# A change to a kernel

A Trainium2 kernel in raw Bass. Each change is traced through the code before it is run; then its result is given, and at the end why.

## The inputs

From the reference program:

~~~python
kernel_name = 'mk_seq_postln_d1_jaxref_r8_1f2560'
_drawn_inputs = setup_inputs
def setup_inputs(seed: int=0):
    np.random.seed(seed)
    _w = jnp.asarray
    def _L0_attn_setup():
        import jax, jax.numpy as jnp
        import numpy as np
        import math
        NUM_HEADS = 16
        key = jax.random.key(seed)
        ks = jax.random.split(key, 5)
        B, S, D = (2, 256, 256)
        scale = 1.0 / math.sqrt(D)
        return {'x': jax.random.normal(ks[0], (B, S, D), dtype=jnp.float32), 'Wq': jax.random.normal(ks[1], (D, D), dtype=jnp.float32) * scale, 'Wk': jax.random.normal(ks[2], (D, D), dtype=jnp.float32) * scale, 'Wv': jax.random.normal(ks[3], (D, D), dtype=jnp.float32) * scale, 'Wp': jax.random.normal(ks[4], (D, D), dtype=jnp.float32) * scale}
    _L0_attn_in = _L0_attn_setup()
    def _L0_ffn_setup():
        import jax, jax.numpy as jnp
        import numpy as np
        H, I, E, K = (256, 96, 8, 2)
        NUM_LOADED = 8
        key = jax.random.key(seed)
        ks = jax.random.split(key, 5)
        scale = 0.02
        return {'hidden_states': jax.random.normal(ks[0], (2, 128, H), dtype=jnp.float32), 'router_w': jax.random.normal(ks[1], (E, H), dtype=jnp.float32) * scale, 'gate_w': jax.random.normal(ks[2], (E, I, H), dtype=jnp.float32) * scale, 'up_w': jax.random.normal(ks[3], (E, I, H), dtype=jnp.float32) * scale, 'down_w': jax.random.normal(ks[4], (E, H, I), dtype=jnp.float32) * scale}
    _L0_ffn_in = _L0_ffn_setup()
    _d = {'L0_attn_x': _L0_attn_in['x'], 'L0_attn_Wq': _L0_attn_in['Wq'], 'L0_attn_Wk': _L0_attn_in['Wk'], 'L0_attn_Wv': _L0_attn_in['Wv'], 'L0_attn_Wp': _L0_attn_in['Wp'], 'L0_ffn_router_w': _L0_ffn_in['router_w'], 'L0_ffn_gate_w': _L0_ffn_in['gate_w'], 'L0_ffn_up_w': _L0_ffn_in['up_w'], 'L0_ffn_down_w': _L0_ffn_in['down_w']}
    _x0 = _d['L0_attn_x']
    _d['L0_attn_x'] = jax.random.normal(jax.random.fold_in(jax.random.key(seed), 1), (2, 512, 256), dtype=_x0.dtype)
    del _x0
    return _d
def setup_inputs(seed=0):
    import zlib
    import numpy as np
    out = dict(_drawn_inputs(seed))
    spreads = {}
    factors = {'L0_ffn_router_w': 8.0,
     'L0_ffn_gate_w': 7.777,
     'L0_ffn_up_w': 7.713,
     'L0_ffn_down_w': 7.692}
    for name, (base, spread) in spreads.items():
        noise = np.random.default_rng([zlib.crc32(name.encode()), seed]).standard_normal(out[name].shape)
        drawn = base * np.exp(spread * noise) if base else spread * noise
        out[name] = jnp.asarray(drawn.astype(out[name].dtype))
    for name, factor in factors.items():
        out[name] = (out[name] * factor).astype(out[name].dtype)
    return out
~~~

## The kernel

This version passes the check below. Parts that the changes do not touch are left out, as marked.

~~~python
from contextlib import ExitStack
import concourse.bass as bass
from concourse import mybir
F32 = mybir.dt.float32
F32R = mybir.dt.float32r
BF16 = mybir.dt.bfloat16
U32 = mybir.dt.uint32
ALU = mybir.AluOpType
ACT = mybir.ActivationFunctionType
AX = mybir.AxisListType
P = 128
B, S, D = 2, 512, 256
H, HD = 16, 16
KC = D // P
NT = S // P
QH = 4
NQ = H // QH
G = B * NQ
E, I = 8, 96
EI = E * I
FC = EI // P
EPS = 1e-5
SCALE = HD ** -0.5
MASKED = -1e30
STACK = 4 * HD
MAXROW = 96
SLOTS = 3
SEG = [0, 512, 896, 1152]
PTW = 1280
VW = 32
UNITS1 = [(3, [h]) for h in range(4)] + [(2, [h]) for h in range(4)] + [(1, [0, 1]), (1, [2, 3]), (0, [0, 1, 2, 3])]
UNITS2 = [(3 - t, hs) for t, hs in UNITS1]
NU = len(UNITS1)
CONSTS = 7 + 2 * SLOTS
CONSTS_ALL = CONSTS + E + 7
MASK_AFTER = [4, 8, 10, 11]
LEAD = NU + 5
def chain(b):
    return [("OTR", b, 0), ("OTR", b, 1), ("Y", b, 0), ("Y", b, 1), ("LN1", b, 0), ("XT", b, 0), ("XT", b, 1),
            ("RL", b, 0), ("RT", b, 0), ("RC", b, 0)]
def make_plan():
    plan = [("PROJ", 0, n) for n in range(4)] + [("V", 0, n) for n in range(4)]
    second = [("PROJ", 1, n) for n in range(4)] + [("V", 1, n) for n in range(4)]
    links = []
    for s in range(G * NU + LEAD):
        if s < G * NU:
            plan.append(("S1", s // NU, s % NU))
        if s >= 2 and second:
            plan.append(second.pop(0))
        if s >= NU and s % NU == 0 and s <= G * NU:
            plan.append(("NM", s // NU - 1, 0))
        if s >= LEAD:
            g, u = divmod(s - LEAD, NU)
            plan.append(("S2", g, u))
            if g >= 1 and u in (2, 4, 6, 8):
                plan.append(("PV", g - 1, u // 2 - 1))
            if g >= 1 and u == 9:
                plan.append(("OC", g - 1, 0))
            if g >= 1 and u == 10:
                plan.append(("OT", g - 1, 0))
                if g == NQ:
                    links = chain(0)
            if links and u % 2 and u < 10:
                plan.append(links.pop(0))
            if g in (1, 2, 3) and u in (1, 3, 5, 7):
                plan.append(("GH", 0, 4 * (g - 1) + u // 2))
    plan += links
    links = chain(1)
    plan += [("PV", G - 1, j) for j in range(NT)] + [("OC", G - 1, 0), ("GU", 0, 0), ("OT", G - 1, 0)]
    n_links = {1: 2, 2: 3, 3: 0, 4: 3, 5: 1, 6: 0, 7: 1}
    for n in range(1, B * FC + 3):
        if n < B * FC:
            plan.append(("GU", n // FC, n % FC))
        for _ in range(n_links.get(n, 0)):
            plan.append(links.pop(0))
        if n - 1 < B * FC:
            plan.append(("CB", (n - 1) // FC, (n - 1) % FC))
        if 0 <= n - 2 < B * FC:
            plan.append(("DN", (n - 2) // FC, (n - 2) % FC))
            if (n - 2) % FC == FC - 1:
                plan.append(("LN2", (n - 2) // FC, 0))
    assert not links
    return plan
PLAN = make_plan()
MISC = {s: n for n, s in enumerate([s for s in PLAN if s[0] in ("OT", "OTR", "Y", "XT", "RL", "RT", "RC")])}
PROJ_BANK = {s: n for n, s in enumerate([s for s in PLAN if s[0] in ("PROJ", "V")])}
def layer_kernel(nc, xT_d, x_d, wqkv_d, wp_d, wr_d, wgu_d, wd_d, out_d):
    with ExitStack() as ctx:
        def sb(name, shape, dt=F32):
            return ctx.enter_context(nc.sbuf_tensor(name, shape, dt))
        def sem(name):
            return ctx.enter_context(nc.semaphore(name))
# ... lines 93 to 95 left out
        gu_raw = early[:, 0:KC * 2 * EI].rearrange("p (k n) -> p k n", k=KC)
        wp = sb("wp", [P, KC, D])
        wd_raw = sb("wd_raw", [P, FC, D])
# ... lines 99 to 102 left out
        gu_hi = qk[0][:, 0:3].rearrange("p a k n -> p (a k n)").rearrange("p (k n) -> p k n", k=KC)
        gu_lo = qk[1][:, 0:3].rearrange("p a k n -> p (a k n)").rearrange("p (k n) -> p k n", k=KC)
# ... lines 105 to 107 left out
        h_hl = flat[0][:, 0:3 * 2 * S].rearrange("p (r a n) -> p r a n", r=3, a=2)
        wd_hl = flat[2][:, 0:2 * FC * D].rearrange("p (a c n) -> p a c n", a=2, c=FC)
        pt = sb("pt", [P, 2, QH, PTW])
        temps = pt[:, 0].rearrange("p h n -> p (h n)")
        silu_g = temps[:, 0:2 * S].rearrange("p (r n) -> p r n", r=2)
        gated = temps[:, 2 * S:4 * S].rearrange("p (r n) -> p r n", r=2)
        hidden = temps[:, 4 * S:6 * S].rearrange("p (r n) -> p r n", r=2)
        ot = sb("ot", [P, 2, S])
        attn = sb("attn", [P, NT, D])
        attnT = sb("attnT", [P, KC, S])
        x1T = sb("x1T", [P, 2, B, KC, S], F32R)
        mx = sb("mx", [P, 2, NT, QH])
        nm = [sb("nm_hi", [QH, S], F32R), sb("nm_lo", [QH, S], F32R)]
        rden = sb("rden", [P, 2, NT, QH])
        stats = sb("stats", [P, 2 * B * NT, 6])
        mv = sb("mv", [P, 2 * B * NT, 2])
        std = sb("std", [P, 2 * B * NT])
        rstd = sb("rstd", [P, 2 * B * NT])
        lgT = sb("lgT", [2 * E, S])
        lg2 = sb("lg2", [P, NT, E])
# ... lines 128 to 138 left out
        ident = sb("ident", [P, P])
        identb = sb("identb", [P, P], BF16)
        maskb = sb("maskb", [P, P], BF16)
        spread = attnT[0:2 * E].rearrange("p k n -> p (k n)")[:, 0:EI]
        spread_r = sb("spread_r", [2 * E, EI], F32R)
        iota_e = sb("iota_e", [P, E])
        eps = sb("eps", [P, 1])
        bank = [ctx.enter_context(nc.psum_tensor(f"bank{n}", [P, 512], F32)) for n in range(8)]
        s1_bank, s2_bank, pv_bank, nm_bank, misc = bank[0:3], bank[3:5], bank[5], bank[6], bank[7]
        proj_bank = bank[3:7]
        ffn_bank, coef_bank, y_bank = bank[0:3], bank[6], bank[3:5]
        def gate_bank(n):
            return ffn_bank[2 * n % 3]
        def up_bank(n):
            return ffn_bank[(2 * n + 1) % 3]
        ld_xT = [sem(f"ld_xT{b}") for b in range(B)]
        ld_wp, ld_x, ld_wr, ld_gu, ld_wd = (sem(n) for n in ("ld_wp", "ld_x", "ld_wr", "ld_gu", "ld_wd"))
        ld_w = [sem(f"ld_w{n}") for n in "qkv"]
        consts = sem("consts")
        pool_own = sem("pool_own")
# ... lines 159 to 165 left out
        nm_t = sem("nm_t")
        nm_hi = sem("nm_hi_done")
        nm_lo = sem("nm_lo_done")
# ... lines 169 to 172 left out
        pv = sem("pv")
        ot_copied = sem("ot_copied")
        m_full = sem("m_full")
        m_read = sem("m_read")
        dve_own = sem("dve_own")
        attn_done = sem("attn_done")
        attnT_done = sem("attnT_done")
        stat_done = sem("stat_done")
        std_done = sem("std_done")
        ln_done = sem("ln_done")
        x1T_hi = sem("x1T_hi")
        x1T_done = sem("x1T_done")
# ... lines 185 to 189 left out
        gu_hi_done = sem("gu_hi_done")
        gu_split = sem("gu_split")
        wd_split = sem("wd_split")
# ... lines 193 to 197 left out
        hid = sem("hid")
        hid_hi = sem("hid_hi")
        hid_lo = sem("hid_lo")
        down = sem("down")
        y_read = sem("y_read")
        stored = sem("stored")
        block = ctx.enter_context(nc.Block())
        @block.sync
        def _(sp):
            sp.dma_start(xT[:, :, 0:S], xT_d[:, :, 0:S]).then_inc(ld_xT[0], 16)
            sp.dma_start(wqkv[:, 0], wqkv_d[:, 0]).then_inc(ld_w[0], 16)
            sp.dma_start(wqkv[:, 2], wqkv_d[:, 2]).then_inc(ld_w[2], 16)
            def fill(g):
                b, c, r = g // NQ, g % NQ // 2, 64 * (g % 2)
                sp.wait_ge(qk_lo, 4 * b + 2 * c + 2)
                sp.wait_ge(qk_hi, 4 * b + 2 * c + 2)
                if g >= SLOTS:
                    sp.wait_ge(s2, NU * (g - SLOTS + 1))
                for side, parts in ((0, (0, 1, 0, 1)), (1, (2, 2, 3, 3))):
                    for n, part in enumerate(parts):
                        sp.dma_start(stacks[HD * n:HD * n + HD, g % SLOTS, side, :, :].bitcast(F32),
                                     qk[b][r:r + 64, part, c, :].bitcast(F32)).then_inc(filled[g % SLOTS], 16)
            fill(0)
            sp.dma_start(xT[:, :, S:2 * S], xT_d[:, :, S:2 * S]).then_inc(ld_xT[1], 16)
            fill(1)
            fill(2)
            sp.dma_start(x[:, :, :], x_d).then_inc(ld_x, 16)
            sp.dma_start(wp[:, :, :], wp_d).then_inc(ld_wp, 16)
            sp.dma_start(wr_raw[:, :, :], wr_d).then_inc(ld_wr, 16)
            sp.dma_start(wd_raw[:, :, :], wd_d).then_inc(ld_wd, 16)
            for step, g, u in PLAN:
                if step == "NM":
                    sp.wait_ge(nm_hi, g + 1)
                    sp.wait_ge(nm_lo, g + 1)
                    for n in range(2):
                        sp.dma_start(stacks[MAXROW + n:MAXROW + n + 1, g % SLOTS, 1, :, :].bitcast(F32),
                                     nm[n][:, :].bitcast(F32)).then_inc(nm_in, 16)
                    if g == 0:
                        sp.wait_ge(proj, len(PROJ_BANK))
                        sp.dma_start(gu_raw, wgu_d).then_inc(ld_gu, 16)
                if step == "S2" and u == NU - 1 and g + SLOTS < G:
                    fill(g + SLOTS)
                if step == "LN2":
                    sp.wait_ge(ln_done, 2 + g + 1)
                    sp.dma_start(out_d[:, g * NT:(g + 1) * NT, :], x[:, g * NT:(g + 1) * NT, :]).then_inc(stored, 16)
            sp.wait_ge(stored, 16 * B)
        @block.gpsimd
        def _(pool):
            made = 0
            def make(ins):
                nonlocal made
                made += 1
                ins.then_inc(consts, 1)
                pool.wait_ge(consts, made)
            make(nc.gpsimd.memset(ident[:, :], 0.0))
            make(nc.gpsimd.affine_select(out=ident[:, :], in_=ident[:, :], compare_op=ALU.not_equal, fill=1.0, base=0,
# ... lines 254 to 261 left out
            make(nc.gpsimd.memset(vv[:, :, :, HD:HD + 1], 1.0))
            make(nc.gpsimd.memset(vv[:, :, :, HD + 1:VW], 0.0))
            assert made == CONSTS
            make(nc.gpsimd.memset(eps[:, :], EPS))
            for e in range(E):
                make(nc.gpsimd.memset(iota_e[:, e:e + 1], float(e)))
            make(nc.gpsimd.memset(spread[:, :], 0.0))
# ... lines 269 to 272 left out
            make(nc.gpsimd.tensor_copy(spread_r[:, :], spread[:, :]))
            pool.wait_ge(ld_wr, 16)
            make(nc.gpsimd.tensor_copy(wr[:, :, 0:E], wr_raw[:, :, :]))
            make(nc.gpsimd.tensor_tensor(wr[:, :, E:2 * E], wr_raw[:, :, :], wr[:, :, 0:E].bitcast(F32), ALU.subtract))
            assert made == CONSTS_ALL
            own = 0
            pieces = [(k, slice(n * 256, n * 256 + 256)) for k in range(KC) for n in range(6)]
            for step, g, u in PLAN:
                if step == "S2" and u + 1 in MASK_AFTER:
                    j = MASK_AFTER.index(u + 1)
                    pool.wait_ge(exp_done, NU * g + u + 1)
                    v = pt[:, g % 2, :, SEG[j]:SEG[j] + P]
                    nc.gpsimd.affine_select(out=v, in_=v, compare_op=ALU.is_ge, fill=0.0, base=0,
                                            pattern=[[0, QH], [1, P]], channel_multiplier=-1).then_inc(masked, 1)
                    if g == 5 and j == 0:
                        for n in range(SLOTS):
                            pool.wait_ge(filled[n], 128 * ((G - 1 - n) // SLOTS + 1))
                    if g >= 5:
                        for k, cols in pieces[4 * (g - 5) + j:4 * (g - 5) + j + 1]:
                            n = 4 * (g - 5) + j
                            pool.wait_ge(gu_hi_done, n + 1)
                            nc.gpsimd.tensor_tensor(gu_lo[:, k, cols], gu_raw[:, k, cols], gu_hi[:, k, cols].bitcast(F32),
                                                    ALU.subtract).then_inc(gu_split, 1)
                    if g >= 6 and j >= 1:
                        c = 3 * (g - 6) + j - 1
                        if c == 0:
                            pool.wait_ge(ld_wd, 16)
                        nc.gpsimd.tensor_copy(wd_hl[:, 0, c, :], wd_raw[:, c, :]).then_inc(pool_own, 1)
                        own += 1
                        pool.wait_ge(pool_own, own)
                        nc.gpsimd.tensor_tensor(wd_hl[:, 1, c, :], wd_raw[:, c, :], wd_hl[:, 0, c, :].bitcast(F32),
                                                ALU.subtract).then_inc(wd_split, 1)
                if step == "CB":
                    n = FC * g + u
                    pool.wait_ge(hid_hi, n + 1)
                    if n >= 3:
                        pool.wait_ge(down, n - 2)
                    nc.gpsimd.tensor_tensor(h_hl[:, n % 3, 1, :], hidden[:, n % 2, :], h_hl[:, n % 3, 0, :].bitcast(F32),
                                            ALU.subtract).then_inc(hid_lo, 1)
        @block.scalar
        def _(act):
            act.dma_start(wqkv[:, 1], wqkv_d[:, 1]).then_inc(ld_w[1], 16)
            for step, g, u in PLAN:
                if step == "PROJ":
                    act.wait_ge(proj, PROJ_BANK[step, g, u] + 1)
                    nc.scalar.copy(qk[g][:, 2 * (u % 2), u // 2, :], proj_bank[PROJ_BANK[step, g, u] % 4][:, :]).then_inc(qk_hi, 1)
                elif step == "V":
                    act.wait_ge(proj, PROJ_BANK[step, g, u] + 1)
                    nc.scalar.copy(vv[:, g * NT + u, :, 0:HD],
                                   proj_bank[PROJ_BANK[step, g, u] % 4][:, 0:D].rearrange("p (h d) -> p h d", h=H)).then_inc(v_done, 1)
                elif step == "GH":
                    if u == 0:
                        act.wait_ge(ld_gu, 16)
                        act.wait_ge(filled[0], 256)
                        act.wait_ge(filled[1], 128)
                        act.wait_ge(filled[2], 128)
                    k, cols = u // 6, slice(u % 6 * 256, u % 6 * 256 + 256)
                    nc.scalar.copy(gu_hi[:, k, cols], gu_raw[:, k, cols]).then_inc(gu_hi_done, 1)
                elif step == "NM":
                    act.wait_ge(nm_t, g + 1)
                    if g >= 1:
                        act.wait_ge(nm_in, 32 * g)
                    nc.scalar.mul(nm[0][:, :], nm_bank[0:QH, :], -1.0).then_inc(nm_hi, 1)
                elif step == "S2":
                    j, heads = UNITS2[u]
                    w = S - P * j
                    n = NU * g + u
                    act.wait_ge(s2, n + 1)
                    if g >= 2 and u == 0:
                        act.wait_ge(pv, NT * (g - 1))
                    nc.scalar.activation(pt[:, g % 2, heads[0]:heads[-1] + 1, SEG[j]:SEG[j] + w],
                                         s2_bank[n % 2][:, 0:w * len(heads)].rearrange("p (h n) -> p h n", h=len(heads)),
                                         ACT.Exp, scale=SCALE).then_inc(exp_done, 1)
                elif step == "OC":
                    act.wait_ge(pv, NT * (g + 1))
                    if g >= 2:
                        act.wait_ge(m_full, MISC["OT", g - 2, 0] + 1)
                    nc.scalar.copy(ot[:, g % 2, :], pv_bank[:, :]).then_inc(ot_copied, 1)
                elif step == "OTR":
                    act.wait_ge(m_full, MISC[step, g, u] + 1)
                    if g == 0 and u == 0:
                        act.wait_ge(consts, CONSTS_ALL)
                    nc.scalar.copy(attnT[:, u, :], misc[:, :]).then_inc(m_read, 1)
                elif step == "LN1":
                    act.wait_ge(stat_done, NT * (g + 1))
                    act.wait_ge(consts, CONSTS_ALL)
                    nc.scalar.activation(std[:, NT * g:NT * g + NT], mv[:, NT * g:NT * g + NT, 1], ACT.Sqrt,
                                         bias=eps[:, :]).then_inc(std_done, 1)
                elif step == "LN2":
                    n = NT * (B + g)
                    act.wait_ge(stat_done, n + NT)
                    nc.scalar.activation(std[:, n:n + NT], mv[:, n:n + NT, 1], ACT.Sqrt, bias=eps[:, :]).then_inc(std_done, 1)
                elif step == "XT":
                    act.wait_ge(m_full, MISC[step, g, u] + 1)
                    nc.scalar.copy(x1T[:, 0, g, u, :], misc[:, :]).then_inc(x1T_hi, 1)
                elif step == "RL":
                    act.wait_ge(m_full, MISC[step, g, u] + 1)
                    nc.scalar.copy(lgT[:, :], misc[0:2 * E, :]).then_inc(m_read, 1)
                elif step == "RT":
                    act.wait_ge(gap_done, g + 1)
                    nc.scalar.activation(th[:, :], gap[:, :], ACT.Tanh, scale=0.5).then_inc(th_done, 1)
                elif step == "GU":
                    n = FC * g + u
                    act.wait_ge(gate, n + 1)
                    if n == 0:
                        act.wait_ge(pv, NT * G)
                    if n >= 2:
                        act.wait_ge(gated_done, n - 1)
                    nc.scalar.activation(silu_g[:, n % 2, :], gate_bank(n)[:, :], ACT.Silu).then_inc(silu_done, 1)
                    if n == B * FC - 1:
                        nc.scalar.preload_act_table(ACT.Sqrt)
                elif step == "CB":
                    n = FC * g + u
                    act.wait_ge(hid, n + 1)
                    if n >= 3:
                        act.wait_ge(down, n - 2)
                    nc.scalar.copy(h_hl[:, n % 3, 0, :], hidden[:, n % 2, :]).then_inc(hid_hi, 1)
        @block.vector
        def _(dve):
            own = 0
            def then(ins):
                nonlocal own
                own += 1
                ins.then_inc(dve_own, 1)
                dve.wait_ge(dve_own, own)
            def norm_stats(n):
                then(nc.vector.bn_stats(stats[:, n, :], x[:, n % (B * NT), :]))
                nc.vector.bn_aggr(mv[:, n, :], stats[:, n, :]).then_inc(stat_done, 1)
            def norm_apply(first, count):
                dve.wait_ge(std_done, first // NT + 1)
                then(nc.vector.reciprocal(rstd[:, first:first + NT], std[:, first:first + NT]))
                for n in range(first, first + NT):
                    t = n % (B * NT)
                    last = nc.vector.tensor_scalar(x[:, t, :], x[:, t, :], mv[:, n, 0:1], rstd[:, n:n + 1],
                                                   ALU.subtract, ALU.mult)
                last.then_inc(ln_done, 1)
            for step, g, u in PLAN:
                if step == "PROJ":
# ... lines 411 to 413 left out
                    nc.vector.tensor_tensor(qk[g][:, side + 1, u // 2, :], proj_bank[n % 4][:, :],
                                            qk[g][:, side, u // 2, :].bitcast(F32), ALU.subtract).then_inc(qk_lo, 1)
                elif step == "S1":
                    t, heads = UNITS1[u]
                    w = P * (t + 1)
                    n = NU * g + u
                    dve.wait_ge(s1, n + 1)
                    nc.vector.tensor_reduce(mx[:, g % 2, t, heads[0]:heads[-1] + 1],
                                            s1_bank[n % 3][:, 0:w * len(heads)].rearrange("p (h n) -> p h n", h=len(heads)),
                                            AX.X, ALU.max).then_inc(s1_read, 1)
                elif step == "NM":
                    dve.wait_ge(nm_hi, g + 1)
                    nc.vector.scalar_tensor_tensor(out=nm[1][:, :], in0=nm_bank[0:QH, :], scalar=-1.0,
                                                   in1=nm[0][:, :].bitcast(F32), op0=ALU.mult,
                                                   op1=ALU.subtract).then_inc(nm_lo, 1)
                elif step == "OT":
                    m = misc[:, :].rearrange("p (t h c) -> p t h c", t=NT, h=QH)
# ... lines 431 to 433 left out
                    then(nc.vector.reciprocal(rden[:, g % 2], m[:, :, :, HD]))
                    q = g % NQ
                    o = attn[:, :, q * 64:q * 64 + 64].rearrange("p t (h d) -> p t h d", h=QH)
                    for t in range(NT):
                        last = nc.vector.tensor_tensor(o[:, t], m[:, t, :, 0:HD],
                                                       rden[:, g % 2, t, :].unsqueeze(2).to_broadcast([P, QH, HD]), ALU.mult)
                        if t < NT - 1:
                            continue
                        last.then_inc(attn_done, 1)
                    dve.wait_ge(attn_done, g + 1)
                    nc.vector.engine_nop().then_inc(m_read, 1) if False else dve.sem_inc(m_read, 1)
                elif step == "Y":
                    dve.wait_ge(m_full, MISC[step, g, u] + 1)
                    if g == 0 and u == 0:
                        dve.wait_ge(ld_x, 16)
                    t = g * NT + 2 * u
                    own_x = x[:, t:t + 2, :].rearrange("p t n -> p (t n)")
                    nc.vector.tensor_tensor(own_x, misc[:, :], own_x, ALU.add).then_inc(m_read, 1)
                    dve.wait_ge(m_read, MISC[step, g, u] + 1)
                    norm_stats(t)
                    norm_stats(t + 1)
                elif step == "LN1":
                    norm_apply(NT * g, NT)
                elif step == "LN2":
                    dve.wait_ge(down, FC * (g + 1))
                    for u2 in range(2):
                        t = g * NT + 2 * u2
                        own_x = x[:, t:t + 2, :].rearrange("p t n -> p (t n)")
                        nc.vector.tensor_tensor(own_x, y_bank[u2][:, :], own_x, ALU.add).then_inc(y_read, 1)
                        dve.wait_ge(y_read, 2 * g + u2 + 1)
                        norm_stats(B * NT + t)
                        norm_stats(B * NT + t + 1)
                    norm_apply(NT * (B + g), NT)
                elif step == "XT":
                    dve.wait_ge(x1T_hi, KC * g + u + 1)
                    nc.vector.tensor_tensor(x1T[:, 1, g, u, :], misc[:, :], x1T[:, 0, g, u, :].bitcast(F32),
                                            ALU.subtract).then_inc(x1T_done, 1)
                    dve.wait_ge(x1T_done, KC * g + u + 1)
                    dve.sem_inc(m_read, 1)
                elif step == "RT":
                    m = misc[:, 0:NT * 2 * E].rearrange("p (t n) -> p t n", t=NT)
                    dve.wait_ge(m_full, MISC[step, g, u] + 1)
                    then(nc.vector.tensor_copy(lg2[:, :, :], m[:, :, E:2 * E]))
                    nc.vector.tensor_tensor(lg[:, :, :], m[:, :, 0:E], lg2[:, :, :], ALU.add).then_inc(m_read, 1)
                    dve.wait_ge(m_read, MISC[step, g, u] + 1)
                    for t in range(NT):
                        last = nc.vector.max(top[:, t, :], lg[:, t, :])
# ... lines 481 to 499 left out
                    nc.vector.tensor_tensor(coefhl[:, :, E:2 * E], coef[:, :, :], coefhl[:, :, 0:E],
                                            ALU.subtract).then_inc(coef_done, 1)
                elif step == "RC":
                    dve.wait_ge(m_full, MISC[step, g, u] + 1)
                    nc.vector.tensor_copy(coefT[:, g, :], misc[0:2 * E, :]).then_inc(coefT_done, 1)
                    dve.wait_ge(coefT_done, g + 1)
                    dve.sem_inc(m_read, 1)
                elif step == "GU":
                    n = FC * g + u
                    dve.wait_ge(silu_done, n + 1)
                    if n >= 2:
                        dve.wait_ge(hid, n - 1)
                    dve.wait_ge(up, n + 1)
                    nc.vector.tensor_tensor(gated[:, n % 2, :], up_bank(n)[:, :], silu_g[:, n % 2, :],
                                            ALU.mult).then_inc(gated_done, 1)
                elif step == "CB":
                    n = FC * g + u
                    dve.wait_ge(coefs, n + 1)
                    dve.wait_ge(gated_done, n + 1)
                    if n >= 2:
                        dve.wait_ge(hid_lo, n - 1)
                    nc.vector.tensor_tensor(hidden[:, n % 2, :], coef_bank[:, :], gated[:, n % 2, :],
                                            ALU.mult).then_inc(hid, 1)
        @block.tensor
        def _(pe):
            def misc_free(step):
                if MISC[step] >= 1:
                    pe.wait_ge(m_read, MISC[step])
            for step, g, u in PLAN:
                if step in ("PROJ", "V"):
                    n = PROJ_BANK[step, g, u]
                    if g == 0 and (step == "PROJ" and u < 2 or step == "V" and u == 0):
                        pe.wait_ge(ld_w[1 - u % 2 if step == "PROJ" else 2], 16)
                    if n == 0 or step == "PROJ" and g == 1 and u == 0:
                        pe.wait_ge(ld_xT[g], 16)
# ... lines 535 to 564 left out
                elif step == "NM":
# ... lines 566 to 568 left out
                        pe.wait_ge(v_done, 8)
                    else:
                        pe.wait_ge(nm_lo, g)
                    for t in range(NT):
                        last = nc.tensor.transpose(nm_bank[0:QH, t * P:t * P + P], mx[:, g % 2, t, :], ident[:, :])
                    last.then_inc(nm_t, 1)
                elif step == "S2":
                    j, heads = UNITS2[u]
                    w = S - P * j
# ... lines 578 to 618 left out
                    last.then_inc(m_full, 1)
                elif step == "XT":
                    misc_free((step, g, u))
                    pe.wait_ge(ln_done, g + 1)
                    for t in range(NT):
                        last = nc.tensor.transpose(misc[:, t * P:t * P + P], x[:, g * NT + t, u * P:u * P + P], ident[:, :])
                    last.then_inc(m_full, 1)
                elif step == "RL":
                    misc_free((step, g, u))
                    pe.wait_ge(x1T_done, KC * (g + 1))
                    pe.wait_ge(consts, CONSTS_ALL)
                    for k in range(KC):
                        for part in (1, 0):
# ... lines 632 to 673 left out
                elif step == "DN":
                    n = FC * g + u
                    pe.wait_ge(hid_hi, n + 1)
                    pe.wait_ge(hid_lo, n + 1)
                    if n == 0:
                        pe.wait_ge(wd_split, FC)
                        pe.wait_ge(exp_done, NU * G)
                    if u == 0 and g >= 1:
                        pe.wait_ge(y_read, 2 * g)
                    for t in range(NT):
                        for part, w in ((1, 0), (0, 1), (0, 0)):
                            last = nc.tensor.matmul(y_bank[t // 2][:, t % 2 * D:t % 2 * D + D],
                                                    h_hl[:, n % 3, part, t * P:t * P + P], wd_hl[:, w, u, :],
                                                    start=(u == 0 and t % 2 == 0 and part == 1),
                                                    stop=(u == FC - 1 and part == 0 and w == 0), skip_group_check=True)
                    last.then_inc(down, 1)
def kernel(L0_attn_x, L0_attn_Wq, L0_attn_Wk, L0_attn_Wv, L0_attn_Wp, L0_ffn_router_w, L0_ffn_gate_w, L0_ffn_up_w, L0_ffn_down_w):
    import numpy as np
    import concourse.bacc as bacc
    from concourse.bass_utils import run_bass_kernel_spmd
    def rows(a):
        return np.ascontiguousarray(a.reshape(-1, P, a.shape[1]).transpose(1, 0, 2))
    def by_group(w):
        return w.T.reshape(D, NQ, QH, HD).transpose(0, 1, 3, 2).reshape(D, D)
    x = np.asarray(L0_attn_x).reshape(B * S, D)
    wq, wk, wv, wp = (np.asarray(w) for w in (L0_attn_Wq, L0_attn_Wk, L0_attn_Wv, L0_attn_Wp))
    gate, up, down = (np.asarray(w) for w in (L0_ffn_gate_w, L0_ffn_up_w, L0_ffn_down_w))
    arrays = {
        "xT": rows(x.T), "x": rows(x),
        "wqkv": np.ascontiguousarray(np.stack([rows(by_group(wq)), rows(by_group(wk)), rows(wv.T)], axis=1)),
        "wp": rows(wp.T), "wr": rows(np.asarray(L0_ffn_router_w).T),
        "wgu": rows(np.concatenate([gate.reshape(EI, D).T, up.reshape(EI, D).T], axis=1)),
        "wd": rows(down.transpose(0, 2, 1).reshape(EI, D)),
    }
    nc = bacc.Bacc("TRN2", target_bir_lowering=False, num_devices=1)
    aps = [nc.dram_tensor(n + "_dram", a.shape, mybir.dt.from_np(a.dtype), kind="ExternalInput").ap() for n, a in arrays.items()]
    out = nc.dram_tensor("out_dram", [P, B * NT, D], F32, kind="ExternalOutput").ap()
    layer_kernel(nc, *aps, out)
    r = run_bass_kernel_spmd(nc, [{n + "_dram": a for n, a in arrays.items()}], core_ids=[0])
    return np.ascontiguousarray(r.results[0]["out_dram"].transpose(1, 0, 2)).reshape(B, S, D)
~~~

## The check

Each version is built for the chip and then run in the instruction-level simulator with its race detector on. The run must end, and the outputs must be finite and agree with the reference within bounds. A version can fail by a data race, a semaphore race, a deadlock, NaN or inf, wrong values, a read of memory that it has not written, or a refusal by the build. The simulator fills memory that was never written with NaN and refuses most reads of bytes that still belong to an earlier tile.

## Change 1, to the kernel above

~~~diff
--- before.py
+++ after.py
@@ -66,19 +66,21 @@
                 plan.append(("GH", 0, 4 * (g - 1) + u // 2))
     plan += links
     links = chain(1)
-    plan += [("PV", G - 1, j) for j in range(NT)] + [("OC", G - 1, 0), ("GU", 0, 0), ("OT", G - 1, 0)]
-    n_links = {1: 2, 2: 3, 3: 0, 4: 3, 5: 1, 6: 0, 7: 1}
-    for n in range(1, B * FC + 3):
+    plan += [("GU", 0, 0)] + [("PV", G - 1, j) for j in range(NT)] + [("OC", G - 1, 0), ("GU", 0, 1), ("OT", G - 1, 0)]
+    n_links = {2: 2, 3: 2, 4: 1, 5: 2, 6: 1, 7: 1, 8: 1}
+    for n in range(2, B * FC + 3):
         if n < B * FC:
             plan.append(("GU", n // FC, n % FC))
+        if 0 <= n - 3 < B * FC:
+            plan.append(("HL", (n - 3) // FC, (n - 3) % FC))
+        if n - 2 < B * FC:
+            plan.append(("CB", (n - 2) // FC, (n - 2) % FC))
         for _ in range(n_links.get(n, 0)):
             plan.append(links.pop(0))
-        if n - 1 < B * FC:
-            plan.append(("CB", (n - 1) // FC, (n - 1) % FC))
-        if 0 <= n - 2 < B * FC:
-            plan.append(("DN", (n - 2) // FC, (n - 2) % FC))
-            if (n - 2) % FC == FC - 1:
-                plan.append(("LN2", (n - 2) // FC, 0))
+        if 0 <= n - 3 < B * FC:
+            plan.append(("DN", (n - 3) // FC, (n - 3) % FC))
+            if (n - 3) % FC == FC - 1:
+                plan.append(("LN2", (n - 3) // FC, 0))
     assert not links
     return plan
 PLAN = make_plan()
@@ -110,18 +112,18 @@
         pt = sb("pt", [P, 2, QH, PTW])
         temps = pt[:, 0].rearrange("p h n -> p (h n)")
         silu_g = temps[:, 0:2 * S].rearrange("p (r n) -> p r n", r=2)
-        gated = temps[:, 2 * S:4 * S].rearrange("p (r n) -> p r n", r=2)
-        hidden = temps[:, 4 * S:6 * S].rearrange("p (r n) -> p r n", r=2)
+        gated = temps[:, 2 * S:5 * S].rearrange("p (r n) -> p r n", r=3)
+        hidden = temps[:, 5 * S:7 * S].rearrange("p (r n) -> p r n", r=2)
         ot = sb("ot", [P, 2, S])
         attn = sb("attn", [P, NT, D])
         attnT = sb("attnT", [P, KC, S])
         x1T = sb("x1T", [P, 2, B, KC, S], F32R)
-        mx = sb("mx", [P, 2, NT, QH])
-        nm = [sb("nm_hi", [QH, S], F32R), sb("nm_lo", [QH, S], F32R)]
+        mx = sb("mx", [P, 2, QH, NT])
+        nm = [sb("nm_hi", [QH * NT, P], F32R), sb("nm_lo", [QH * NT, P], F32R)]
         rden = sb("rden", [P, 2, NT, QH])
         stats = sb("stats", [P, 2 * B * NT, 6])
         mv = sb("mv", [P, 2 * B * NT, 2])
-        std = sb("std", [P, 2 * B * NT])
+        var_eps = sb("var_eps", [P, 2 * B * NT])
         rstd = sb("rstd", [P, 2 * B * NT])
         lgT = sb("lgT", [2 * E, S])
         lg2 = sb("lg2", [P, NT, E])
@@ -142,7 +144,7 @@
         spread = attnT[0:2 * E].rearrange("p k n -> p (k n)")[:, 0:EI]
         spread_r = sb("spread_r", [2 * E, EI], F32R)
         iota_e = sb("iota_e", [P, E])
-        eps = sb("eps", [P, 1])
+        minus_half = sb("minus_half", [P, 2])
         bank = [ctx.enter_context(nc.psum_tensor(f"bank{n}", [P, 512], F32)) for n in range(8)]
         s1_bank, s2_bank, pv_bank, nm_bank, misc = bank[0:3], bank[3:5], bank[5], bank[6], bank[7]
         proj_bank = bank[3:7]
@@ -178,7 +180,7 @@
         attn_done = sem("attn_done")
         attnT_done = sem("attnT_done")
         stat_done = sem("stat_done")
-        std_done = sem("std_done")
+        rstd_done = sem("rstd_done")
         ln_done = sem("ln_done")
         x1T_hi = sem("x1T_hi")
         x1T_done = sem("x1T_done")
@@ -238,9 +240,10 @@
                 if step == "S2" and u == NU - 1 and g + SLOTS < G:
                     fill(g + SLOTS)
                 if step == "LN2":
-                    sp.wait_ge(ln_done, 2 + g + 1)
-                    sp.dma_start(out_d[:, g * NT:(g + 1) * NT, :], x[:, g * NT:(g + 1) * NT, :]).then_inc(stored, 16)
-            sp.wait_ge(stored, 16 * B)
+                    for t in range(g * NT, g * NT + NT, 2):
+                        sp.wait_ge(ln_done, (B * NT + t) // 2 + 1)
+                        sp.dma_start(out_d[:, t:t + 2, :], x[:, t:t + 2, :]).then_inc(stored, 16)
+            sp.wait_ge(stored, 16 * B * NT // 2)
         @block.gpsimd
         def _(pool):
             made = 0
@@ -262,7 +265,7 @@
             make(nc.gpsimd.memset(vv[:, :, :, HD:HD + 1], 1.0))
             make(nc.gpsimd.memset(vv[:, :, :, HD + 1:VW], 0.0))
             assert made == CONSTS
-            make(nc.gpsimd.memset(eps[:, :], EPS))
+            make(nc.gpsimd.memset(minus_half[:, :], -0.5))
             for e in range(E):
                 make(nc.gpsimd.memset(iota_e[:, e:e + 1], float(e)))
             make(nc.gpsimd.memset(spread[:, :], 0.0))
@@ -276,7 +279,11 @@
             make(nc.gpsimd.tensor_tensor(wr[:, :, E:2 * E], wr_raw[:, :, :], wr[:, :, 0:E].bitcast(F32), ALU.subtract))
             assert made == CONSTS_ALL
             own = 0
-            pieces = [(k, slice(n * 256, n * 256 + 256)) for k in range(KC) for n in range(6)]
+            def then(ins):
+                nonlocal own
+                own += 1
+                ins.then_inc(pool_own, 1)
+                pool.wait_ge(pool_own, own)
             for step, g, u in PLAN:
                 if step == "S2" and u + 1 in MASK_AFTER:
                     j = MASK_AFTER.index(u + 1)
@@ -287,28 +294,24 @@
                     if g == 5 and j == 0:
                         for n in range(SLOTS):
                             pool.wait_ge(filled[n], 128 * ((G - 1 - n) // SLOTS + 1))
-                    if g >= 5:
-                        for k, cols in pieces[4 * (g - 5) + j:4 * (g - 5) + j + 1]:
-                            n = 4 * (g - 5) + j
-                            pool.wait_ge(gu_hi_done, n + 1)
-                            nc.gpsimd.tensor_tensor(gu_lo[:, k, cols], gu_raw[:, k, cols], gu_hi[:, k, cols].bitcast(F32),
-                                                    ALU.subtract).then_inc(gu_split, 1)
-                    if g >= 6 and j >= 1:
-                        c = 3 * (g - 6) + j - 1
-                        if c == 0:
-                            pool.wait_ge(ld_wd, 16)
-                        nc.gpsimd.tensor_copy(wd_hl[:, 0, c, :], wd_raw[:, c, :]).then_inc(pool_own, 1)
-                        own += 1
-                        pool.wait_ge(pool_own, own)
-                        nc.gpsimd.tensor_tensor(wd_hl[:, 1, c, :], wd_raw[:, c, :], wd_hl[:, 0, c, :].bitcast(F32),
-                                                ALU.subtract).then_inc(wd_split, 1)
-                if step == "CB":
-                    n = FC * g + u
-                    pool.wait_ge(hid_hi, n + 1)
-                    if n >= 3:
-                        pool.wait_ge(down, n - 2)
-                    nc.gpsimd.tensor_tensor(h_hl[:, n % 3, 1, :], hidden[:, n % 2, :], h_hl[:, n % 3, 0, :].bitcast(F32),
-                                            ALU.subtract).then_inc(hid_lo, 1)
+                    for n in range(2 * j, 2 * j + 2) if g == 5 else range(8 + j, 9 + j) if g == 6 else ():
+                        k, cols = n // 6, slice(n % 6 * 256, n % 6 * 256 + 256)
+                        pool.wait_ge(gu_hi_done, n + 1)
+                        nc.gpsimd.tensor_tensor(gu_lo[:, k, cols], gu_raw[:, k, cols], gu_hi[:, k, cols].bitcast(F32),
+                                                ALU.subtract).then_inc(gu_split, 1)
+                    if g == G - 1 and j == NT - 1:
+                        pool.wait_ge(ld_wd, 16)
+                        for c in range(FC):
+                            then(nc.gpsimd.tensor_copy(wd_hl[:, 0, c, :], wd_raw[:, c, :]))
+                            nc.gpsimd.tensor_tensor(wd_hl[:, 1, c, :], wd_raw[:, c, :], wd_hl[:, 0, c, :].bitcast(F32),
+                                                    ALU.subtract).then_inc(wd_split, 1)
+                if step == "LN1" or step == "LN2":
+                    first = NT * g if step == "LN1" else NT * (B + g)
+                    for n in range(first, first + NT, 2):
+                        pool.wait_ge(stat_done, n + 2)
+                        then(nc.gpsimd.tensor_scalar(var_eps[:, n:n + 2], mv[:, n:n + 2, 1], EPS, None, ALU.add))
+                        nc.gpsimd.tensor_tensor(rstd[:, n:n + 2], var_eps[:, n:n + 2], minus_half[:, :],
+                                                ALU.pow).then_inc(rstd_done, 1)
         @block.scalar
         def _(act):
             act.dma_start(wqkv[:, 1], wqkv_d[:, 1]).then_inc(ld_w[1], 16)
@@ -332,7 +335,7 @@
                     act.wait_ge(nm_t, g + 1)
                     if g >= 1:
                         act.wait_ge(nm_in, 32 * g)
-                    nc.scalar.mul(nm[0][:, :], nm_bank[0:QH, :], -1.0).then_inc(nm_hi, 1)
+                    nc.scalar.mul(nm[0][:, :], nm_bank[0:QH * NT, 0:P], -1.0).then_inc(nm_hi, 1)
                 elif step == "S2":
                     j, heads = UNITS2[u]
                     w = S - P * j
@@ -353,15 +356,6 @@
                     if g == 0 and u == 0:
                         act.wait_ge(consts, CONSTS_ALL)
                     nc.scalar.copy(attnT[:, u, :], misc[:, :]).then_inc(m_read, 1)
-                elif step == "LN1":
-                    act.wait_ge(stat_done, NT * (g + 1))
-                    act.wait_ge(consts, CONSTS_ALL)
-                    nc.scalar.activation(std[:, NT * g:NT * g + NT], mv[:, NT * g:NT * g + NT, 1], ACT.Sqrt,
-                                         bias=eps[:, :]).then_inc(std_done, 1)
-                elif step == "LN2":
-                    n = NT * (B + g)
-                    act.wait_ge(stat_done, n + NT)
-                    nc.scalar.activation(std[:, n:n + NT], mv[:, n:n + NT, 1], ACT.Sqrt, bias=eps[:, :]).then_inc(std_done, 1)
                 elif step == "XT":
                     act.wait_ge(m_full, MISC[step, g, u] + 1)
                     nc.scalar.copy(x1T[:, 0, g, u, :], misc[:, :]).then_inc(x1T_hi, 1)
@@ -375,17 +369,15 @@
                     n = FC * g + u
                     act.wait_ge(gate, n + 1)
                     if n == 0:
-                        act.wait_ge(pv, NT * G)
+                        act.wait_ge(pv, NT * (G - 1))
                     if n >= 2:
                         act.wait_ge(gated_done, n - 1)
                     nc.scalar.activation(silu_g[:, n % 2, :], gate_bank(n)[:, :], ACT.Silu).then_inc(silu_done, 1)
-                    if n == B * FC - 1:
-                        nc.scalar.preload_act_table(ACT.Sqrt)
                 elif step == "CB":
                     n = FC * g + u
                     act.wait_ge(hid, n + 1)
                     if n >= 3:
-                        act.wait_ge(down, n - 2)
+                        act.wait_ge(down, 2 * (n - 2))
                     nc.scalar.copy(h_hl[:, n % 3, 0, :], hidden[:, n % 2, :]).then_inc(hid_hi, 1)
         @block.vector
         def _(dve):
@@ -398,12 +390,11 @@
             def norm_stats(n):
                 then(nc.vector.bn_stats(stats[:, n, :], x[:, n % (B * NT), :]))
                 nc.vector.bn_aggr(mv[:, n, :], stats[:, n, :]).then_inc(stat_done, 1)
-            def norm_apply(first, count):
-                dve.wait_ge(std_done, first // NT + 1)
-                then(nc.vector.reciprocal(rstd[:, first:first + NT], std[:, first:first + NT]))
-                for n in range(first, first + NT):
-                    t = n % (B * NT)
-                    last = nc.vector.tensor_scalar(x[:, t, :], x[:, t, :], mv[:, n, 0:1], rstd[:, n:n + 1],
+            def norm_apply(n):
+                dve.wait_ge(rstd_done, n // 2 + 1)
+                for i in range(n, n + 2):
+                    t = i % (B * NT)
+                    last = nc.vector.tensor_scalar(x[:, t, :], x[:, t, :], mv[:, i, 0:1], rstd[:, i:i + 1],
                                                    ALU.subtract, ALU.mult)
                 last.then_inc(ln_done, 1)
             for step, g, u in PLAN:
@@ -418,12 +409,12 @@
                     w = P * (t + 1)
                     n = NU * g + u
                     dve.wait_ge(s1, n + 1)
-                    nc.vector.tensor_reduce(mx[:, g % 2, t, heads[0]:heads[-1] + 1],
+                    nc.vector.tensor_reduce(mx[:, g % 2, heads[0]:heads[-1] + 1, t],
                                             s1_bank[n % 3][:, 0:w * len(heads)].rearrange("p (h n) -> p h n", h=len(heads)),
                                             AX.X, ALU.max).then_inc(s1_read, 1)
                 elif step == "NM":
                     dve.wait_ge(nm_hi, g + 1)
-                    nc.vector.scalar_tensor_tensor(out=nm[1][:, :], in0=nm_bank[0:QH, :], scalar=-1.0,
+                    nc.vector.scalar_tensor_tensor(out=nm[1][:, :], in0=nm_bank[0:QH * NT, 0:P], scalar=-1.0,
                                                    in1=nm[0][:, :].bitcast(F32), op0=ALU.mult,
                                                    op1=ALU.subtract).then_inc(nm_lo, 1)
                 elif step == "OT":
@@ -434,14 +425,10 @@
                     then(nc.vector.reciprocal(rden[:, g % 2], m[:, :, :, HD]))
                     q = g % NQ
                     o = attn[:, :, q * 64:q * 64 + 64].rearrange("p t (h d) -> p t h d", h=QH)
-                    for t in range(NT):
-                        last = nc.vector.tensor_tensor(o[:, t], m[:, t, :, 0:HD],
-                                                       rden[:, g % 2, t, :].unsqueeze(2).to_broadcast([P, QH, HD]), ALU.mult)
-                        if t < NT - 1:
-                            continue
-                        last.then_inc(attn_done, 1)
+                    nc.vector.tensor_tensor(o, m[:, :, :, 0:HD], rden[:, g % 2].unsqueeze(3).to_broadcast([P, NT, QH, HD]),
+                                            ALU.mult).then_inc(attn_done, 1)
                     dve.wait_ge(attn_done, g + 1)
-                    nc.vector.engine_nop().then_inc(m_read, 1) if False else dve.sem_inc(m_read, 1)
+                    dve.sem_inc(m_read, 1)
                 elif step == "Y":
                     dve.wait_ge(m_full, MISC[step, g, u] + 1)
                     if g == 0 and u == 0:
@@ -453,17 +440,19 @@
                     norm_stats(t)
                     norm_stats(t + 1)
                 elif step == "LN1":
-                    norm_apply(NT * g, NT)
+                    norm_apply(NT * g)
+                    norm_apply(NT * g + 2)
                 elif step == "LN2":
-                    dve.wait_ge(down, FC * (g + 1))
-                    for u2 in range(2):
-                        t = g * NT + 2 * u2
+                    for m in range(2):
+                        dve.wait_ge(down, 2 * (FC * g + FC - 1) + m + 1)
+                        t = g * NT + 2 * m
                         own_x = x[:, t:t + 2, :].rearrange("p t n -> p (t n)")
-                        nc.vector.tensor_tensor(own_x, y_bank[u2][:, :], own_x, ALU.add).then_inc(y_read, 1)
-                        dve.wait_ge(y_read, 2 * g + u2 + 1)
+                        nc.vector.tensor_tensor(own_x, y_bank[m][:, :], own_x, ALU.add).then_inc(y_read, 1)
+                        dve.wait_ge(y_read, 2 * g + m + 1)
                         norm_stats(B * NT + t)
                         norm_stats(B * NT + t + 1)
-                    norm_apply(NT * (B + g), NT)
+                    norm_apply(NT * (B + g))
+                    norm_apply(NT * (B + g) + 2)
                 elif step == "XT":
                     dve.wait_ge(x1T_hi, KC * g + u + 1)
                     nc.vector.tensor_tensor(x1T[:, 1, g, u, :], misc[:, :], x1T[:, 0, g, u, :].bitcast(F32),
@@ -507,19 +496,22 @@
                 elif step == "GU":
                     n = FC * g + u
                     dve.wait_ge(silu_done, n + 1)
-                    if n >= 2:
-                        dve.wait_ge(hid, n - 1)
+                    if n >= 3:
+                        dve.wait_ge(hid, n - 2)
                     dve.wait_ge(up, n + 1)
-                    nc.vector.tensor_tensor(gated[:, n % 2, :], up_bank(n)[:, :], silu_g[:, n % 2, :],
+                    nc.vector.tensor_tensor(gated[:, n % 3, :], up_bank(n)[:, :], silu_g[:, n % 2, :],
                                             ALU.mult).then_inc(gated_done, 1)
                 elif step == "CB":
                     n = FC * g + u
                     dve.wait_ge(coefs, n + 1)
                     dve.wait_ge(gated_done, n + 1)
-                    if n >= 2:
-                        dve.wait_ge(hid_lo, n - 1)
-                    nc.vector.tensor_tensor(hidden[:, n % 2, :], coef_bank[:, :], gated[:, n % 2, :],
+                    nc.vector.tensor_tensor(hidden[:, n % 2, :], coef_bank[:, :], gated[:, n % 3, :],
                                             ALU.mult).then_inc(hid, 1)
+                elif step == "HL":
+                    n = FC * g + u
+                    dve.wait_ge(hid_hi, n + 1)
+                    nc.vector.tensor_tensor(h_hl[:, n % 3, 1, :], hidden[:, n % 2, :], h_hl[:, n % 3, 0, :].bitcast(F32),
+                                            ALU.subtract).then_inc(hid_lo, 1)
         @block.tensor
         def _(pe):
             def misc_free(step):
@@ -569,9 +561,8 @@
                         pe.wait_ge(v_done, 8)
                     else:
                         pe.wait_ge(nm_lo, g)
-                    for t in range(NT):
-                        last = nc.tensor.transpose(nm_bank[0:QH, t * P:t * P + P], mx[:, g % 2, t, :], ident[:, :])
-                    last.then_inc(nm_t, 1)
+                    nc.tensor.transpose(nm_bank[0:QH * NT, 0:P], mx[:, g % 2].rearrange("p h t -> p (h t)"),
+                                        ident[:, :]).then_inc(nm_t, 1)
                 elif step == "S2":
                     j, heads = UNITS2[u]
                     w = S - P * j
@@ -619,7 +610,7 @@
                     last.then_inc(m_full, 1)
                 elif step == "XT":
                     misc_free((step, g, u))
-                    pe.wait_ge(ln_done, g + 1)
+                    pe.wait_ge(ln_done, 2 * (g + 1))
                     for t in range(NT):
                         last = nc.tensor.transpose(misc[:, t * P:t * P + P], x[:, g * NT + t, u * P:u * P + P], ident[:, :])
                     last.then_inc(m_full, 1)
@@ -686,7 +677,8 @@
                                                     h_hl[:, n % 3, part, t * P:t * P + P], wd_hl[:, w, u, :],
                                                     start=(u == 0 and t % 2 == 0 and part == 1),
                                                     stop=(u == FC - 1 and part == 0 and w == 0), skip_group_check=True)
-                    last.then_inc(down, 1)
+                        if t % 2:
+                            last.then_inc(down, 1)
 def kernel(L0_attn_x, L0_attn_Wq, L0_attn_Wk, L0_attn_Wv, L0_attn_Wp, L0_ffn_router_w, L0_ffn_gate_w, L0_ffn_up_w, L0_ffn_down_w):
     import numpy as np
     import concourse.bacc as bacc
~~~

### Trace

1. The diff, hunk by hunk.
- Plan tail: GU(0) moves before the last PVs, GU(1) before the last OT. New HL steps appear, CB lags GU by 2, HL and DN by 3, and links now follow CB. `n_links` is rewritten.
- Buffers: `gated` gets 3 slots and `hidden` moves to 5S:7S. `mx` becomes [P,2,QH,NT], `nm` becomes [16,128], `std` becomes `var_eps`, and `eps` becomes `minus_half`.
- Semaphores: `std_done` becomes `rstd_done`. `ln_done`, `down` and `stored` count pairs.
- Pool: gu_lo pieces are regrouped, the wd split moves to the last mask, and rstd is formed by `ALU.pow`. The CB work leaves Pool.
- ACT: the NM shape, the Sqrt steps and the preload go. The GU(0) wait becomes pv 28, and the CB wait becomes `2 * (n - 2)`.
- DVE: paired norm_apply, new mx index, one OT multiply, GU/CB waits, HL.
- PE: one NM transpose, XT wait `2 * (g + 1)`, two `down` increments per DN.

2. Does early GU(0) overwrite live `pt`? `temps` is `pt[:, 0]`, used by even groups. Group 6 is the last of them, and its PVs end at pv = 4*7 = 28, which is `act.wait_ge(pv, NT * (G - 1))`. Group 7 uses `pt[:, 1]`. `temps` has 4*1280 = 5120 elements per partition, and `hidden` ends at 7*512 = 3584. The ranges silu 0:1024, gated 1024:2560 and hidden 2560:3584 are disjoint. Closed. The PE waits of GU are left out.

3. Does the new `nm` reach `stacks` in the right order? `mx[:, g % 2]` viewed as "p (h t)" transposes to row 4h+t, column p. Flat order is h*512 + t*128 + p, which is the destination row [QH, S]. Both sides of the DMA hold 2048 elements. The transpose output is 16 partitions by 128 columns in bank 6, and both ACT and DVE read `nm_bank[0:QH * NT, 0:P]`. The values agree.

4. Are the pair counts right? Pool adds `rstd_done` for n = 0, 2 | 4, 6 | 8, 10 | 12, 14, giving 1..8. `norm_apply(0)` waits 1, `norm_apply(6)` waits 4, `norm_apply(14)` waits 8. XT(0) waits ln_done 2 and XT(1) waits 4. The store of t = 0 waits 5, and t = 6 waits 8. `stored` ends at 16*8//2 = 64 with four DMAs. `stat_done` for n+2 gives 2..16. `minus_half` is written by Pool under `make`, which waits, before use. `mv` is ordered by `stat_done`. Both Pool operands are in SBUF. The Trainium skill does not say whether Pool accepts `pow` in tensor_tensor.

5. Split counts: g == 5 gives n = 0..7, g == 6 gives 8..11, so `gu_split` reaches 12. The wd loop gives `wd_split` 6, matching `pe.wait_ge(wd_split, FC)`. `filled` is waited at g == 5, j == 0, before the first gu_lo write. Counts close.

6. Are `gated`, `hidden` and `h_hl` reused safely? GU(n) writes `gated[n % 3]` after hid n-2, so CB(n-3) has completed. For GU(3), that is hid 1. CB(n) writes `hidden[n % 2]`. ACT's copy n-2 has finished, since HL(n-2) already waited hid_hi n-1. HL(n-2)'s own read is earlier on the same DVE queue. PSUM's page in the Trainium skill calls that queue strict FIFO, and HL(n-1) sits between them; completion itself carries no semaphore. This stays a small doubt. `h_hl[n % 3]` high part: ACT waits down 2(n-2), both increments of DN(n-3). The low part is written after hid_hi n+1, which follows that same wait.

7. Is every CB placed after the coefficients it needs? The loop body order is GU(n), HL(n-3), CB(n-2), links, DN(n-3). Link totals are 2+2+1+2+1+1+1 = 10, equal to the chain length, so the assert holds.
- n=2: GU 2, CB 0, OTR, OTR.
- n=3: GU 3, HL 0, CB 1, Y, Y, DN 0.
- n=4: CB 2, LN1. n=5: CB 3, XT, XT. n=6: CB 4, RL. n=7: CB 5, RT.
- n=8: GU 8, HL 5, CB 6, then RC(1), DN 5, LN2(0).

CB 6 is ("CB", 1, 0), the first coefficient block of batch 1. RC(1,0) comes after it.

8. Does that order matter? On DVE, RC writes `coefT[:, g, :]` and increments `coefT_done`. CB does `dve.wait_ge(coefs, n + 1)`, which is coefs >= 7 for CB 6. `coef_bank` for batch 1 is formed from `coefT[:, 1]`, and DVE only writes that at RC(1,0), behind its own CB 6. The coefs increment must come from PE, whose coefficient lines are left out. They are unchanged, and in the passing plan they had to be ordered after the DVE write of `coefT` on another engine. Any semaphore showing that write, such as `coefT_done` at 2 or the matching `m_read`, is raised only in DVE's RC(1,0) or after it.

9. Could a different engine order let it through? Every engine runs `for step, g, u in PLAN`. PE meets CB(1,0) before RC(1,0), so even the RC transpose that raises `m_full` is not issued. DVE waits coefs 7, PE waits for the RC result, and neither passes. The old plan had n=7: GU 7, RC, then CB 6, so RC preceded it there. The batch 0 chain is drained by `plan += links` before the tail, so CBs 0..5 are served.

10. Do other waiters escape? ACT CB 6 waits hid 7, which never comes. SP waits ln_done 5, and LN2(0) is behind CB 6 on DVE. The run stops in the middle of the tail with no store issued.

11. Weighing: the cycle at CB 6 between PE and DVE is present on every schedule. Were the unseen PE wait absent, the alternative would be a read of `coefT[:, 1]` before RC(1,0) writes it. The same-engine reuse of `hidden` and the Pool `pow` are weaker doubts that would come earlier. The expected result is a deadlock at the first coefficient block of batch 1.

Verdict before the run: it deadlocks (chance of passing: 4 in 100).

### Result

The version deadlocked.

~~~text
DeadlockException: Deadlock detected!
simulate(): machine quiescent with 13 timeline(s) still parked — deadlock:
  Core 0: DVE waits for PE, PE waits for DVE.
  Core 0: DVE is stuck at I-1233 (EventSemaphore, just before kernel.py:508): coefs (Sem150) is 6 and must be >= 7. PE I-2504 (Matmult, kernel.py:663) would add 1, but comes 1 instruction after I-2503, where PE is stuck; 5 more instructions would add to it.
  Core 0: PE is stuck at I-2503 (EventSemaphore, just before kernel.py:663): coefT_done (Sem144) is 1 and must be >= 2. DVE I-1236 (TensorCopy, kernel.py:493) would add 1, but comes 2 instructions after I-1233, where DVE is stuck.
  Core 0: PL is stuck at I-382 (TensorScalarPtr, kernel.py:312): stat_done (Sem135) is 8 and must be
~~~

## Trying a fix

Steps 7 to 9 found it: DVE lacks `coefs` 7 for CB 6, while PE lacks `coefT_done` 2, raised by RC(1,0) behind that CB. `8: 1` in `n_links` sets it off; RC must precede CB 6, so iteration 7 must issue both RT and RC.

~~~diff
--- before.py
+++ after.py
@@ -68,5 +68,5 @@
     links = chain(1)
     plan += [("GU", 0, 0)] + [("PV", G - 1, j) for j in range(NT)] + [("OC", G - 1, 0), ("GU", 0, 1), ("OT", G - 1, 0)]
-    n_links = {2: 2, 3: 2, 4: 1, 5: 2, 6: 1, 7: 1, 8: 1}
+    n_links = {2: 2, 3: 2, 4: 1, 5: 2, 6: 1, 7: 2}
     for n in range(2, B * FC + 3):
         if n < B * FC:
~~~

Iteration 7 now ends CB 5, RT, RC, DN 4, so `coefT_done` can reach 2 before any engine meets CB 6. The links still total 10, and `MISC` keeps their order. RC's wait on RT has no printed dependence on DN 4. The remaining risk is the tail never reached before: LN2, paired stores and the left-out PE waits. The printed counts there close, so a pass is likely. Chance of passing: 90 in 100.

The patched version passed the check.

The pass confirms that the patch cures the cycle in the simulator; the patched version was not run on a chip. It gives up no part of the change: RC of batch 1 only moves from n = 8 to n = 7. "iteration 7 must issue both RT and RC" is too strong: `6: 2, 7: 1` also puts RC before CB 6. On PE the order of RC before CB 6 is enough: PE may meet CB 6 before `coefT_done` is 2, and then it waits there.

## Why change 1 failed

In-order engines need RC of a batch ahead of that batch's first CB in `PLAN`. The rule follows from the code and the message. Before the change the links stood ahead of CB in each trip, and RC of batch 1 came at n = 7, just before CB 6.

A chip would hang too: the Trainium skill's "Debugging Trainium Hangs" lists unsatisfiable semaphore waits as a cause.

The trace in hindsight. The verdict was right. Steps 7 to 9 decided it by listing n = 8 and pairing the `coefs` wait with the later RC. Steps 8 and 9 rested on left-out PE lines for the `coefT` wait; the message confirms it. Step 9 is wrong on one point: the batch 0 chain is not drained by `plan += links`. Its ten links are popped at u = 1, 3, 5, 7 and 9 of S2 groups 5 and 6, so that line adds nothing; CBs 0 to 5 are served all the same.

Step 10's stop is consistent with Pool parked on `stat_done`. The patched version keeps the Pool `ALU.pow`, and its pass settles that the build and simulator accept it. That pass does not settle the chip, where it was not run.

Step 6 is wrong that "completion itself carries no semaphore". HL(n-2) adds to `hid_lo`, DN(n-2) waits for that on PE ahead of PE's CB(n), and DVE's CB(n) waits for the `coefs` increment of that step. PE's CB lines are left out; this order follows from `PLAN` and the message. The `hidden[n % 2]` reuse is therefore ordered without a `hid_lo` wait on DVE.

To carry over. When a shared plan that in-order engines walk is re-staggered, list each trip and check that no engine's wait (here DVE's wait for `coefs` at CB 6) depends, directly or through another engine, on a step that stands behind that wait in the same engine's order (here RC of batch 1).
